# A change to a kernel

A Trainium2 kernel in raw Bass. Each change is traced through the code before it is run; then its result is given, and at the end why.

## The inputs

From the reference program:

~~~python
kernel_name = 'mk_hybrid_d1_jaxref_r8_d9f480'
~~~

The reference program's inputs, by name, type and shape:

~~~text
L0_attn_a_x: float32 [1, 2048, 128]
L0_attn_a_W_Q: float32 [128, 128]
L0_attn_a_W_K: float32 [128, 128]
L0_attn_a_W_V: float32 [128, 128]
L0_attn_a_W_O: float32 [128, 128]
L0_attn_b_w_qkv: float32 [384, 128]
L0_attn_b_w_out: float32 [128, 128]
L0_ffn_W_r: float32 [128, 128]
L0_ffn_W_k: float32 [128, 128]
L0_ffn_W_v: float32 [128, 128]
L0_ffn_mu_r: float32 [128]
L0_ffn_mu_k: float32 [128]
~~~

## The kernel

This version passes the check below. Parts that the changes do not touch are left out, as marked.

~~~python
from contextlib import ExitStack
from collections import namedtuple
from itertools import zip_longest
from math import factorial, floor
import numpy as np
import concourse.bass as bass
from concourse import mybir
F32 = mybir.dt.float32
BF16 = mybir.dt.bfloat16
F32R = mybir.dt.float32r
I32 = mybir.dt.int32
ALU = mybir.AluOpType
ACT = mybir.ActivationFunctionType
AX = mybir.AxisListType
P = 128
T = 2048
D = 128
H = 16
HD = D // H
TILES = T // P
CH = 512
NCH = T // CH
TPC = CH // P
G = H // 4
PAIRS = H // 2
EPS = 1e-5
HALVES = 2
PRODUCTS = HALVES * HALVES
POS_ROWS = 4
CONST_ROWS = POS_ROWS + HALVES
STRIDE, PROD_ROW, SHIFT_ROW = 8, 4, 56
SIDE = 64
BOUND = 30.0
SHIFT = -32.0
UNDERFLOW = 104.0
FAR_GROUPS = 2
LOG2_E, LN2_HIGH, LN2_LOW = 1.4426950408889634, 0.693359375, -2.12194440054690583e-4
TO_INTEGER = 1.5 * 2.0 ** 23
LEAST = -87.0
V1 = HD + 1
WARM_UP = 1
KEEP = 4
W_Q, W_K, W_V, W_O, W_R, W_KK, W_VV, W_QKV, W_OUT, MU_R, MU_K = (
    0, 128, 256, 384, 512, 640, 768, 896, 1280, 1408, 1409)
N_W = 1410
W_FIRST = W_O
C_ID, C_SAME, C_TRI, C_BLK, C_HM, C_CQ, C_SQ, C_CK, C_SK = 0, 128, 256, 384, 512, 528, 656, 784, 912
N_C = 1040
C_FIRST = C_BLK
B_ID, B_TRI = 0, 128
N_B = 256
def program(nc, x_in, w_in, c_in, cb_in, krow_in, qrow_in, out):
    with ExitStack() as ctx:
        def sb(name, shape, dt):
            return ctx.enter_context(nc.sbuf_tensor(name, shape, dt))
        def sem(name):
            return ctx.enter_context(nc.semaphore(name))
        ps = ctx.enter_context(nc.psum_tensor("ps", [P, 8, CH], F32))
        probs = sb("probs", [P, 3 * 4 * CH], F32)
        x = sb("x", [P, TILES, D], F32)
        vaug = sb("vaug", [P, TILES, H * V1], F32)
        ot = sb("ot", [P, CH], F32)
        o_inv = sb("o_inv", [P, 4 * TPC], F32)
        att = sb("att", [P, NCH * CH], F32)
        w = sb("w", [P, N_W], F32)
        cs = sb("cs", [P, N_C], F32)
        cb = sb("cb", [P, N_B], BF16)
        stats = sb("stats", [P, NCH, TPC, 6], F32)
        mv = sb("mv", [P, NCH, TPC, 2], F32)
        veps = sb("veps", [P, NCH, TPC], F32)
        rstd = sb("rstd", [P, NCH, TPC], F32)
        negmean = sb("negmean", [P, NCH, TPC], F32)
        shift_by = sb("shift_by", [P, NCH, TPC], F32)
        neghalf = sb("neghalf", [P, TPC], F32)
        gram = sb("gram", [P, 3, P], F32)
        fourth = sb("fourth", [P, 1], F32)
        largest = sb("largest", [1, 1], F32)
        flag = sb("flag", [1, 1], I32)
        warm = sb("warm", [P, 2], F32)
        far = sb("far", [P, (NCH - 1) * FAR_GROUPS, 4 * TPC, V1], F32)
        summed = sb("summed", [P, 4 * TPC, V1], F32)
        negmax = sb("negmax", [P, H * TILES], F32)
        omu = sb("omu", [P, 2], F32)
        rden = sb("rden", [P, TILES * H], F32)
        parts_last = sb("parts_last", [P, 2, HALVES, CH], F32)
        with ExitStack() as rows:
            def row_tensor(name):
                return rows.enter_context(nc.sbuf_tensor(name, [P, PAIRS, CH], F32R))
            qr = [row_tensor(f"qr{n}") for n in range(NCH)]
            kr = [row_tensor(f"kr{n}") for n in range(NCH - 1)]
            with nc.sbuf_tensor("parts_mid", [P, 2, 2, HALVES, CH], F32) as parts_mid:
                pass
            kr.append(row_tensor(f"kr{NCH - 1}"))
        parts = [[att[:, 0:CH], att[:, 3 * CH:4 * CH]], [att[:, CH:2 * CH], att[:, 2 * CH:3 * CH]]]
        parts = [parts] + [[[z[:, m, i, :] for i in range(HALVES)] for m in range(2)] for z in (parts_mid[:, 0], parts_mid[:, 1], parts_last)]
        scr = sb("scr", [P, 16 * T], F32)
        xt_a = probs[:, 0:T]
        xh_a = probs[:, T:2 * T]
        xt_f = scr[:, 2 * T:3 * T + 1]
        area = [scr[:, T * i:T * (i + 1)] for i in range(2)] + [scr[:, T * i + 8:T * (i + 1) + 8] for i in range(3, 14)]
        (att_t, xh, prev_r, mix_rt, mix_k, relu_k, kact, gate_r, spare, xt_b, q_tmp, qft, prev_k) = area
        k_rot, k_exp, k_relu, k_feat = gate_r, spare, relu_k, kact
        q_rot, q_exp, q_relu, q_feat = prev_r, prev_k, mix_rt, mix_k
        heads_out = mix_k
        k_tmp = att_t
        vb = scr[:, 14 * T + 8:14 * T + 8 + TILES * (D + 1)].rearrange("p (t n) -> p t n", t=TILES)
        kvb = scr[:, 15 * T + CH:15 * T + CH + D + H]
        w_mu = negmax[:, :].rearrange("p (i n) -> p i n", i=2)
        nmt = probs[:, 0:2 * P].rearrange("p (a q) -> p a q", a=2)
        far_x, far_n, far_p, far_probs = (probs[:, 2 * CH * i:2 * CH * (i + 1)].rearrange("p (h q) -> p h q", h=2) for i in range(1, 5))
        far_ot = probs[:, 10 * CH:11 * CH]
        nmp = probs[:, 2 * P:6 * P].rearrange("p (a i q) -> p a i q", a=2, i=HALVES)
        kc = nc.dram_tensor("kc", [NCH, 2, PAIRS, CONST_ROWS, CH], F32, kind="Internal").ap()
        qc = nc.dram_tensor("qc", [NCH, 2, PAIRS, CONST_ROWS, CH], F32, kind="Internal").ap()
        ms = nc.dram_tensor("ms", [2, P, HALVES, P], F32, kind="Internal").ap()
        def sems(names):
            return [sem(s) for s in names.split()]
        x_loaded = [sem(f"x_loaded{n}") for n in range(NCH)]
        x_again = [sem(f"x_again{n}") for n in range(NCH)]
        rows_loaded = [[[sem(f"{m}_rows_loaded{n}_{side}") for side in range(2)] for m in "qk"] for n in range(NCH)]
        const_loaded = [[sem(f"{m}_const_loaded{n}") for m in "qk"] for n in range(NCH)]
        const_copied = [sem(f"const_copied{n}") for n in range(2)]
        first_zeroed, half_zeroed, zeroed = sems("first_zeroed half_zeroed zeroed")
        w_loaded, w_rest, c_loaded, c_rest, cb_loaded, stored = sems("w_loaded w_rest c_loaded c_rest cb_loaded stored")
        ln1_ready = [sem(f"ln1_ready{n}") for n in range(NCH)]
        pool_ready, dve_step = sems("pool_ready dve_step")
        ln_var, ln_rstd, ln_shift, xh_ready, xt_psum, xt_ready = (
            [sem(f"{s}{i}") for i in range(4)] for s in ("ln_var", "ln_rstd", "ln_shift", "xh_ready", "xt_psum", "xt_ready"))
        qk_psum, v_psum, hi_ready, parts_ready, vaug_ready = sems("qk_psum v_psum hi_ready parts_ready vaug_ready")
        v_ready = [sem(f"v_ready{i}") for i in range(2)]
        gram_psum, gram_ready, turns_psum, fourth_ready, bound_psum, flag_ready, branched = sems(
            "gram_psum gram_ready turns_psum fourth_ready bound_psum flag_ready branched")
        g_scores, g_max, g_turned, g_parts, g_stored, g_rows, g_step = sems(
            "g_scores g_max g_turned g_parts g_stored g_rows g_step")
        far_scores, far_exp, far_sums, far_turned, far_kept = sems("far_scores far_exp far_sums far_turned far_kept")
        s_done, exp_done, mask_done, pv_done, ot_ready, o_recip, o_norm = sems(
            "s_done exp_done mask_done pv_done ot_ready o_recip o_norm")
        att_ready, y_psum, y_added = sems("att_ready y_psum y_added")
        mu_ready, shifted, mixed, fk_psum, fr_psum, relu_ready, gate_ready, kact_ready, fv_psum, f_added = sems(
            "mu_ready shifted mixed fk_psum fr_psum relu_ready gate_ready kact_ready fv_psum f_added")
        bq_psum, bk_psum, bv_psum, rot_parts_q, rot_parts_k, bv_ready, rot_ready, rot_last, feat_act, feat_ready, qft_psum, qft_ready, kv_psum, kv_ready = sems(
            "bq_psum bk_psum bv_psum rot_parts_q rot_parts_k bv_ready rot_ready rot_last feat_act feat_ready qft_psum qft_ready kv_psum kv_ready")
        n_psum, n_ready, nt_psum, nt_ready, y2_psum, y2_added = sems("n_psum n_ready nt_psum nt_ready y2_psum y2_added")
        ident = cs[:, C_ID:C_ID + P]
        block = ctx.enter_context(nc.Block())
        def live(c, pair, kb):
            reach = floor((2 * BOUND + UNDERFLOW) * 2.0 ** (pair + 1)) + 1
            return max(0, P * kb - CH * c), min(CH, P * (kb + 1) - 1 + reach - CH * c)
        def pair_blocks(c, pair):
            diagonal = [(TPC * c + j, *live(c, pair, TPC * c + j)) for j in range(TPC)]
            diagonal[0] = (TPC * c, 0, CH)
            full = [(kb, *live(c, pair, kb)) for kb in range(TPC * c) if live(c, pair, kb)[1] > 0]
            if not full:
                return diagonal
            mixed_in = min(TPC - 1, len(full))
            order = [b for pair_of in zip(diagonal, full[:mixed_in]) for b in pair_of]
            return order + diagonal[mixed_in:] + full[mixed_in:]
        def far_blocks(c, pair):
            near = {kb: w1 for kb, _, w1 in pair_blocks(c, pair)}
            return [(kb, near.get(kb, 0)) for kb in range(TPC * (c + 1)) if near.get(kb, 0) < CH]
        Unit = namedtuple("Unit", "c g i lane n last blocks masked step masks")
        ORDER = ((1, 1), (1, 2), (1, 3), (0, 0), (0, 1), (0, 2), (0, 3), (1, 0), (2, 1), (2, 2), (2, 3), (2, 0), (3, 1), (3, 2), (3, 0), (3, 3))
        def units_of(group, lane):
            c, g = group
            both = list(zip_longest(*(pair_blocks(c, 2 * g + u) for u in range(2))))
            return [(c, g, i, lane, i == len(both) - 1, blocks) for i, blocks in enumerate(both)]
        plan = []
        for k, group in enumerate(ORDER):
            units = units_of(group, k % 2)
            for c, g, i, lane, last, blocks in units:
                diagonal = all(b and b[0] >= TPC * c for b in blocks)
                steps_before, masks_before = (plan[-1].step + sum(b is not None for b in plan[-1].blocks),
                                              plan[-1].masks + plan[-1].masked) if plan else (0, 0)
                plan.append(Unit(c, g, i, lane, len(plan), last, blocks, diagonal, steps_before, masks_before))
        ends = [unit for unit in plan if unit.last]
        place = {(unit.c, unit.g): k for k, unit in enumerate(ends)}
        TURN, SCALE = 1, 2
        X_BACK = 8
        DONE_AT, TAKEN_AT = 8, 9
        ASIDE = {9: (0, 0), 10: (0, 1), 12: (0, 2), 13: (1, 0), 14: (1, 1), 15: (1, 2)}
        ASIDES = 3
        assert all(ends[k].i >= TAKEN_AT for k in ASIDE)
        assert all(b.n - a.n >= SCALE for a, b in zip(ends, ends[1:]))
        STEPS = plan[-1].step + sum(b is not None for b in plan[-1].blocks)
        def step_of(unit, u):
            return unit.step + (u if unit.blocks[0] else 0)
        def steps_with(unit):
            return unit.step + sum(b is not None for b in unit.blocks)
        def in_x(unit):
            return unit.n % 4 == 1 and place[unit.c, unit.g] < X_BACK
        def probs_slot(unit):
            i = unit.n
            if in_x(unit):
                return x[:, :, :].rearrange("p t d -> p (t d)").rearrange("p (h q) -> p h q", h=4)
            if i % 4 == 1:
                return parts_last[:, :, :, :].rearrange("p m i q -> p (m i) q")
            k = (0, 0, 1, 2)[i % 4]
            return probs[:, k * 4 * CH:(k + 1) * 4 * CH].rearrange("p (h q) -> p h q", h=4)
        def at_least(eng, s, count):
            if count > 0:
                eng.wait_ge(s, count)
        def cols(n):
            return slice(CH * n, CH * (n + 1))
        def tiles(n):
            return slice(TPC * n, TPC * (n + 1))
        def ln_apply(engine, waits, l, n, dst):
            waits.wait_ge(ln_rstd[l], n + 1)
            for j in range(TPC):
                ins = engine.tensor_scalar(dst[:, P * j:P * (j + 1)], x[:, TPC * n + j, :], negmean[:, n, j:j + 1],
                                           rstd[:, n, j:j + 1], ALU.add, ALU.mult)
            ins.then_inc(xh_ready[l] if l != LN1 else ln1_ready[n], 1)
        def each(*stages):
            for stage in stages:
                for n in range(NCH):
                    stage(n)
        def in_turn(*stages):
            for n in range(NCH + len(stages) - 1):
                for i, stage in enumerate(stages):
                    if stage and 0 <= n - i < NCH:
                        stage(n - i)
        def but_first(stage):
            return lambda n: stage(n) if n else None
        def trail(first, second):
            for n in range(NCH + 1):
                if n < NCH:
                    first(n)
                if n:
                    second(n - 1)
        def low(n):
            return n
        def high(n):
            return 4 + n
        LN1, LN2, LN3, LN4 = range(4)
        ROW_LOADS = 16 * PRODUCTS
        CONST_LOADS = 16 * 2 * 2
        ZEROED = {(1, 1): 1, (0, 0): 2, (2, 1): 3, (2, 0): 4, (3, 0): 5, (3, 1): 6}
        @block.sync
        def _(sp):
            xd = x_in.rearrange("(t p) d -> p t d", p=P)
            def load_x(n):
                sp.dma_start(x[:, tiles(n), :], xd[:, tiles(n), :]).then_inc(x_loaded[n], 16)
            def wait_zeroed(n, m, sides):
                if (n, m) == (0, 1):
                    sp.wait_ge(first_zeroed, 1)
                elif (n, m) == (1, 0):
                    for side in sides:
                        sp.wait_ge(*((first_zeroed, 2), (half_zeroed, 1))[side])
                else:
                    sp.wait_ge(zeroed, ZEROED[n, m])
            def constant_rows(n, m):
                dst, src = ((qr, qc), (kr, kc))[m]
                sp.wait_ge(const_copied[0 if (n, m) in FIRST else 1], 48)
                wait_zeroed(n, m, (0, 1))
                for s in range(2):
                    for a, rows in ((0, slice(0, POS_ROWS)), (SHIFT_ROW, slice(POS_ROWS, CONST_ROWS))):
                        a += SIDE * s
                        sp.dma_start(dst[n][a:a + rows.stop - rows.start, :, :].bitcast(F32),
                                     src[n, s, :, rows].rearrange("j r t -> r j t")).then_inc(const_loaded[n][m], 16)
            def product_rows(n, m, side):
                dst, order = ((qr, (0, 1, 0, 1)), (kr, (0, 0, 1, 1)))[m]
                wait_zeroed(n, m, (side,))
                for i, ready in enumerate((hi_ready, parts_ready)):
                    sp.wait_ge(ready, 2 * n + m + 1)
                    for r in range(PRODUCTS):
                        if order[r] == i:
                            sp.dma_start(dst[n][PROD_ROW + r:P:STRIDE, PAIRS // 2 * side:PAIRS // 2 * (side + 1), :].bitcast(F32),
                                         parts[n][m][i][SIDE * side:SIDE * (side + 1), :]).then_inc(rows_loaded[n][m][side], 16)
            def copy_constants(i, a, b, m):
                dst, src = ((qc, qrow_in), (kc, krow_in))[m]
                sp.dma_start(dst[a:b].rearrange("n s j r t -> (n s j) (r t)"),
                             src[a:b].rearrange("n j t -> (n j) t")).then_inc(const_copied[i], 16)
            FIRST = ((0, 1), (1, 0), (1, 1))
            load_x(0)
            sp.dma_start(w[:, 0:W_FIRST], w_in[:, 0:W_FIRST]).then_inc(w_loaded, 16)
            sp.dma_start(cs[:, 0:C_FIRST], c_in[:, 0:C_FIRST]).then_inc(c_loaded, 16)
            load_x(1)
            for n, m in FIRST:
                copy_constants(0, n, n + 1, m)
            for n in range(2, NCH):
                load_x(n)
            sp.dma_start(cb[:, :], cb_in.bitcast(BF16)).then_inc(cb_loaded, 16)
            for n, m in FIRST:
                constant_rows(n, m)
            for n, m in FIRST:
                product_rows(n, m, 0)
            sp.wait_ge(branched, 1)
            for n, m in FIRST:
                product_rows(n, m, 1)
            copy_constants(1, 0, 1, 0)
            copy_constants(1, 2, NCH, 0)
            copy_constants(1, 2, NCH, 1)
            for n, m in ((0, 0), (2, 0), (2, 1)):
                constant_rows(n, m)
                for side in range(2):
                    product_rows(n, m, side)
            sp.dma_start(cs[:, C_FIRST:N_C], c_in[:, C_FIRST:N_C]).then_inc(c_rest, 16)
            sp.dma_start(w[:, W_FIRST:N_W], w_in[:, W_FIRST:N_W]).then_inc(w_rest, 16)
            for m in range(2):
                constant_rows(NCH - 1, m)
                for side in range(2):
                    product_rows(NCH - 1, m, side)
            sp.wait_ge(flag_ready, 1)
            small = sp.value_load(flag[0:1, 0:1], min_val=0, max_val=1)
            with sp.If(small == 0):
                for n in range(NCH):
                    sp.wait_ge(const_loaded[n][0], CONST_LOADS)
                sp.wait_ge(g_parts, 2)
                sp.dma_start(ms.rearrange("a p i q -> p a (i q)"), nmp.rearrange("p a i q -> p a (i q)")).then_inc(g_stored, 16)
                sp.wait_ge(g_stored, 16)
                for s in range(2):
# ... lines 311 to 327 left out
            def rstd_of(l, n):
                pool.wait_ge(ln_var[l], n + 1)
                nc.gpsimd.tensor_tensor(rstd[:, n], veps[:, n], neghalf[:], ALU.pow).then_inc(ln_rstd[l], 1)
            def shift_of(l, n):
                rstd_of(l, n)
                pool.wait_ge(ln_rstd[l], n + 1)
                nc.gpsimd.tensor_tensor(shift_by[:, n], negmean[:, n], rstd[:, n], ALU.mult).then_inc(ln_shift[l], 1)
            def shift(f, n):
                pool.wait_ge(xt_ready[(LN2, LN4)[f]], n + 1)
                nc.gpsimd.tensor_scalar(prev_r[:, cols(n)], xt_f[:, cols(n)], omu[:, 0:1], 0.0, ALU.mult, ALU.add).then_inc(shifted, 1)
            def turned_qk(n):
                for s, (a, b) in enumerate(((q_rot, q_tmp), (k_rot, k_tmp))):
                    pool.wait_ge((rot_parts_q, rot_parts_k)[s], n + 1)
                    nc.gpsimd.tensor_tensor(a[:, cols(n)], a[:, cols(n)], b[:, cols(n)], ALU.add).then_inc(rot_ready, 1)
# ... lines 342 to 363 left out
        def _(act):
# ... lines 365 to 369 left out
            def turned(psum, ready, n, bank, dst):
                act.wait_ge(psum, n + 1)
                nc.scalar.copy(dst, ps[:, bank, :]).then_inc(ready, 1)
            def take_high(n, s):
                act.wait_ge(qk_psum, 2 * n + s + 1)
                nc.scalar.activation(parts[n][s][0].bitcast(F32R), ps[:, 4 + 2 * s + n % 2, :], ACT.Copy,
                                     scale=(float(HD) ** -0.5, 1.0)[s]).then_inc(hi_ready, 1)
            def take_xt(n):
                turned(xt_psum[LN1], xt_ready[LN1], n, 0, xt_a[:, cols(n)])
            def take_values(n):
                act.wait_ge(v_psum, n + 1)
                act.wait_ge(vaug_ready, 1)
                nc.scalar.copy(vaug[:, tiles(n), 0:H * V1].rearrange("p t (h v) -> p t h v", h=H)[:, :, :, 0:HD],
                               ps[:, 2 + n % 2, :].rearrange("p (t h v) -> p t h v", t=TPC, h=H)).then_inc(v_ready[n % 2], 1)
# ... lines 384 to 394 left out
            def exps(unit):
                slot = probs_slot(unit)
                act.wait_ge(pv_done, unit.n + 1)
                if unit.n == min(other.n for other in plan if other.n % 4 == 1 and not in_x(other)):
                    for m in range(2):
                        for side in range(2):
# ... lines 401 to 410 left out
            def ln_act(l, n):
                act.wait_ge(ln_shift[l], 1 if l == LN2 else n + 1)
                for j in range(TPC):
                    t = TPC * n + j
                    ins = nc.scalar.activation(xh[:, P * t:P * (t + 1)], x[:, t, :], ACT.Identity,
                                               bias=shift_by[:, n, j:j + 1], scale=rstd[:, n, j:j + 1])
                ins.then_inc(xh_ready[l], 1)
            def load_table(f):
                nc.scalar.activation(warm[:, 0:1], neghalf[:, 0:1], f)
            def relu(f, n):
                act.wait_ge(fk_psum, NCH * f + n + 1)
                nc.scalar.activation(relu_k[:, cols(n)], ps[:, high(n), :], ACT.Relu).then_inc(relu_ready, 1)
            def gate(f, n):
                act.wait_ge(fr_psum, NCH * f + n + 1)
                nc.scalar.activation(gate_r[:, cols(n)], ps[:, low(n), :], ACT.Sigmoid).then_inc(gate_ready, 1)
            def take_v(n):
                act.wait_ge(bv_psum, n + 1)
                nc.scalar.copy(vb[:, tiles(n), 0:D], ps[:, high(n), :].rearrange("p (t d) -> p t d", t=TPC)).then_inc(bv_ready, 1)
            def feature_parts(s, n):
                src, e, r = ((q_rot, q_exp, q_relu), (k_rot, k_exp, k_relu))[s]
                act.wait_ge(*((rot_ready, 2 * n + s + 1) if n < NCH - 1 else (rot_last, s + 1)))
                nc.scalar.activation(e[:, cols(n)], src[:, cols(n)], ACT.Exp).then_inc(feat_act, 1)
                nc.scalar.activation(r[:, cols(n)], src[:, cols(n)], ACT.Relu).then_inc(feat_act, 1)
            def turned_f(f, n):
                l = (LN2, LN4)[f]
                turned(xt_psum[l], xt_ready[l], n, low(n), xt_f[:, 1 + CH * n:1 + CH * (n + 1)])
            def turned_b(n):
                turned(xt_psum[LN3], xt_ready[LN3], n, low(n), xt_b[:, cols(n)])
# ... lines 439 to 456 left out
            turned_b(3)
            trail(lambda n: [feature_parts(s, n) for s in range(2)], take_v)
            each(lambda n: turned(qft_psum, qft_ready, n, low(n), qft[:, cols(n)]),
                 lambda n: turned(nt_psum, nt_ready, n, low(n), att_t[:, cols(n)]))
            load_table(ACT.Sigmoid)
            in_turn(lambda n: ln_act(LN4, n), lambda n: turned_f(1, n), lambda n: relu(1, n), lambda n: gate(1, n))
        @block.vector
        def _(dve):
            steps = [0]
            def then(ins):
                steps[0] += 1
                ins.then_inc(dve_step, 1)
                dve.wait_ge(dve_step, steps[0])
            def ln_stats(l, n):
                for j in range(TPC):
                    steps[0] += 1
                    nc.vector.bn_stats(stats[:, n, j, :], x[:, TPC * n + j, :]).then_inc(dve_step, 1)
                for j in range(TPC):
                    dve.wait_ge(dve_step, steps[0] - TPC + 1 + j)
                    ins = nc.vector.bn_aggr(mv[:, n, j, :], stats[:, n, j, :])
                then(ins)
                nc.vector.tensor_scalar(negmean[:, n], mv[:, n, :, 0], -1.0, None, ALU.mult)
                nc.vector.tensor_scalar(veps[:, n], mv[:, n, :, 1], EPS, None, ALU.add).then_inc(ln_var[l], 1)
            def ln1_stats(n):
                dve.wait_ge(x_loaded[n], 16)
                ln_stats(LN1, n)
            def ln1_apply(n):
                if n % 2 == 0:
                    ln_apply(nc.vector, dve, LN1, n, xh_a[:, cols(n)])
            def low_half(n, s):
                dve.wait_ge(hi_ready, 2 * n + s + 1)
                nc.vector.scalar_tensor_tensor(parts[n][s][1], ps[:, 4 + 2 * s + n % 2, :], (float(HD) ** -0.5, 1.0)[s],
                                               parts[n][s][0], ALU.mult, ALU.subtract).then_inc(parts_ready, 1)
            def take_values(n):
                dve.wait_ge(v_psum, n + 1)
                nc.vector.tensor_copy(vaug[:, tiles(n), 0:H * V1].rearrange("p t (h v) -> p t h v", h=H)[:, :, :, 0:HD],
                                      ps[:, 2 + n % 2, :].rearrange("p (t h v) -> p t h v", t=TPC, h=H)).then_inc(v_ready[n % 2], 1)
            def bound(step):
                if step == 0:
                    dve.wait_ge(gram_psum, 1)
                    for i in range(2):
                        ins = nc.vector.tensor_tensor(gram[:, i, :], ps[:, 1, P * i:P * (i + 1)], cs[:, C_SAME:C_SAME + P], ALU.mult)
                    ins.then_inc(gram_ready, 1)
                if step == 1:
                    dve.wait_ge(turns_psum, 1)
                    then(nc.vector.tensor_copy(gram[:, 2, :], ps[:, 1, 0:P]))
                    then(nc.vector.tensor_tensor(gram[:, 2, :], ps[:, 1, P:2 * P], gram[:, 2, :], ALU.mult))
                    nc.vector.tensor_reduce(fourth[:, :], gram[:, 2, :], AX.X, ALU.add).then_inc(fourth_ready, 1)
                if step == 2:
                    dve.wait_ge(bound_psum, 1)
                    then(nc.vector.tensor_reduce(largest[:, :], ps[0:1, 1, 0:P], AX.X, ALU.max))
                    nc.vector.tensor_scalar(flag[0:1, 0:1], largest[:, :], (BOUND * float(HD) ** 0.5 / D) ** 4, None,
                                            ALU.is_le).then_inc(flag_ready, 1)
            nc.vector.memset(vaug[:, :, :].rearrange("p t (h v) -> p t h v", h=H)[:, :, :, HD:V1], 1.0).then_inc(vaug_ready, 1)
            nc.vector.memset(qr[1].bitcast(F32)[:, PAIRS // 2:, :], 0.0).then_inc(half_zeroed, 1)
            ln1_stats(0)
            ln1_apply(0)
            dve.wait_ge(c_loaded, 16)
            ln1_stats(1)
            ln1_stats(2)
            bound(0)
            ln1_stats(3)
            for s in range(2):
                low_half(0, s)
            ln1_apply(2)
            bound(1)
            for n in range(1, NCH):
                low_half(n, 0)
                low_half(n, 1)
                if n == 1:
                    bound(2)
                if n % 2:
                    take_values(n)
            dve.wait_ge(flag_ready, 1)
            small = dve.value_load(flag[0:1, 0:1], min_val=0, max_val=1)
            with dve.If(small == 0):
                nc.vector.memset(rden[:, 0:1], 0.0).then_inc(g_max, 2)
                for qb in range(TILES):
                    for h in range(H):
                        dve.wait_ge(g_scores, H * qb + h + 1)
                        column = P * (h % 2) + 32 * (qb // TPC) + TPC * (h // 2) + qb % TPC
                        nc.vector.tensor_reduce(negmax[:, column:column + 1],
                                                ps[:, 4 * (h % 2):4 * (h % 2) + 4, :].rearrange("p b n -> p (b n)")[:, 0:(qb + 1) * P],
                                                AX.X, ALU.max, negate=True).then_inc(g_max, 1)
                for a in range(2):
                    dve.wait_ge(g_turned, a + 1)
                    nc.vector.tensor_scalar(nmt[:, a, :], ps[:, a, 0:P], SHIFT, None, ALU.add).then_inc(g_step, 1)
                    dve.wait_ge(g_step, 2 * a + 1)
                    nc.vector.tensor_copy(nmp[:, a, 0, :].bitcast(F32R), nmt[:, a, :]).then_inc(g_step, 1)
                    dve.wait_ge(g_step, 2 * a + 2)
                    nc.vector.tensor_tensor(nmp[:, a, 1, :], nmt[:, a, :], nmp[:, a, 0, :], ALU.subtract).then_inc(g_parts, 1)
                dve.wait_ge(pool_ready, 2)
                done, g_steps = [0, 0], [4]
                def go(ins):
                    g_steps[0] += 1
                    ins.then_inc(g_step, 1)
                    dve.wait_ge(g_step, g_steps[0])
                for c in range(1, NCH):
                    for g in range(FAR_GROUPS):
                        nc.vector.memset(far_probs[:, 0, :], 0.0).then_inc(far_exp, 1)
                        for u in range(2):
                            for _, w1 in far_blocks(c, 2 * g + u):
                                done[0] += 1
                                dve.wait_ge(far_scores, done[0])
                                y, n, p, e = (z[:, :, w1:CH] for z in (far_x, far_n, far_p, far_probs))
                                go(nc.vector.tensor_scalar(y, ps[:, 0:2, w1:CH], LEAST, None, ALU.max))
                                go(nc.vector.tensor_scalar(n, y, LOG2_E, TO_INTEGER, ALU.mult, ALU.add))
                                go(nc.vector.tensor_scalar(n, n, -TO_INTEGER, None, ALU.add))
                                go(nc.vector.scalar_tensor_tensor(y, n, -LN2_HIGH, y, ALU.mult, ALU.add))
                                go(nc.vector.scalar_tensor_tensor(y, n, -LN2_LOW, y, ALU.mult, ALU.add))
                                go(nc.vector.tensor_scalar(p, y, 1.0 / factorial(8), None, ALU.mult))
                                for k in range(7, 0, -1):
                                    go(nc.vector.scalar_tensor_tensor(p, p, 1.0 / factorial(k), y, ALU.add, ALU.mult))
                                go(nc.vector.tensor_scalar(n.bitcast(I32), n, 127.0, 2.0 ** 23, ALU.add, ALU.mult))
                                nc.vector.scalar_tensor_tensor(e, p, 1.0, n, ALU.add, ALU.mult).then_inc(far_exp, 1)
                        done[1] += 1
                        dve.wait_ge(far_sums, done[1])
                        nc.vector.transpose(far_ot, ps[:, 6, :]).then_inc(far_turned, 1)
                        dve.wait_ge(far_turned, done[1])
                        nc.vector.tensor_copy(far[:, FAR_GROUPS * (c - 1) + g],
                                              far_ot.rearrange("p (b r) -> p b r", r=32)[:, :, 0:V1]).then_inc(far_kept, 1)
                dve.wait_ge(far_kept, done[1])
            dve.wait_ge(pool_ready, 2)
            def turn_sums(k):
                dve.wait_ge(pv_done, 4 + ends[k].n + 1)
                at_least(dve, o_norm, k)
                nc.vector.transpose(ot[:], ps[:, 6 + ends[k].lane, :]).then_inc(ot_ready, 1)
            def scale(k):
                c, g = ends[k].c, ends[k].g
                for m in range(2):
                    if k == (place[0, 0], 0)[m]:
                        for side in range(2):
                            dve.wait_ge(rows_loaded[0][m][side], ROW_LOADS)
                dve.wait_ge(ot_ready, k + 1)
                sums = ot[:, :].rearrange("p (b r) -> p b r", r=32)
                if c > 0 and g < FAR_GROUPS:
                    then(nc.vector.tensor_tensor(summed[:], sums[:, :, 0:V1], far[:, FAR_GROUPS * (c - 1) + g], ALU.add))
                    sums = summed
                nc.vector.reciprocal(o_inv[:], sums[:, :, HD]).then_inc(o_recip, 1)
                dve.wait_ge(o_recip, k + 1)
                nc.vector.tensor_tensor(att[:, cols(c)].rearrange("p (b r) -> p b r", r=32)[:, :, HD * g:HD * (g + 1)], sums[:, :, 0:HD],
                                        o_inv[:].unsqueeze(2).broadcast_to([P, 4 * TPC, HD]), ALU.mult).then_inc(o_norm, 1)
                if k == max(place[c, i] for i in range(G)):
                    dve.wait_ge(o_norm, k + 1)
                    nc.vector.transpose(att_t[:, cols(c)], att[:, cols(c)]).then_inc(att_ready, 1)
            def add_y(n, bank):
                dve.wait_ge(x_again[n], 16)
                dve.wait_ge(y_psum, n + 1)
                nc.vector.tensor_tensor(x[:, tiles(n), :], ps[:, bank, :].rearrange("p (t d) -> p t d", t=TPC), x[:, tiles(n), :],
                                        ALU.add).then_inc(y_added, 1)
                dve.wait_ge(y_added, n + 1)
                ln_stats(LN2, n)
            def mixes(n, bank):
                dve.wait_ge(xt_psum[LN2], n + 1)
                nc.vector.tensor_copy(xt_f[:, 1 + CH * n:1 + CH * (n + 1)], ps[:, bank, :]).then_inc(xt_ready[LN2], 1)
                dve.wait_ge(xt_ready[LN2], n + 1)
                now, last = xt_f[:, 1 + CH * n:1 + CH * (n + 1)], xt_f[:, cols(n)]
                nc.vector.tensor_scalar(prev_r[:, cols(n)], last, omu[:, 0:1], None, ALU.mult)
                then(nc.vector.tensor_scalar(mix_k[:, cols(n)], last, omu[:, 1:2], None, ALU.mult))
                then(nc.vector.scalar_tensor_tensor(mix_k[:, cols(n)], now, w[:, MU_K:MU_K + 1], mix_k[:, cols(n)], ALU.mult, ALU.add))
                nc.vector.scalar_tensor_tensor(mix_rt[:, cols(n)], now, w[:, MU_R:MU_R + 1], prev_r[:, cols(n)],
                                               ALU.mult, ALU.add).then_inc(mixed, 1)
            def weights_of_mixes():
                dve.wait_ge(c_rest, 16)
                dve.wait_ge(w_rest, 16)
                then(nc.vector.tensor_scalar(omu[:, :], w[:, MU_R:MU_K + 1], -1.0, 1.0, ALU.mult, ALU.add))
                nc.vector.memset(xt_f[:, 0:1], 0.0)
                nc.vector.tensor_scalar(w_mu[:, 0], w[:, W_KK:W_KK + D], w[:, MU_K:MU_K + 1], None, ALU.mult)
                nc.vector.tensor_scalar(w_mu[:, 1], w[:, W_KK:W_KK + D], omu[:, 1:2], None, ALU.mult).then_inc(mu_ready, 1)
            def aside(k):
                turn, n = ASIDE[k]
                bank = 6 + 1 - ends[k].lane
                if turn:
                    mixes(n, bank)
                else:
                    if n == 0:
                        weights_of_mixes()
                    add_y(n, bank)
                    ln_apply(nc.vector, dve, LN2, n, xh[:, cols(n)])
            def follow(unit):
                if unit.masked:
                    w0 = unit.blocks[0][1]
                    slot = probs_slot(unit)[:, :, w0:w0 + P]
                    dve.wait_ge(exp_done, 3 + steps_with(unit))
                    nc.vector.tensor_tensor(slot, slot, cs[:, C_TRI:C_TRI + P].unsqueeze(1).broadcast_to([P, 4, P]),
                                            ALU.min).then_inc(mask_done, 1)
                for k, end in enumerate(ends):
                    if unit.n == end.n + TURN:
                        turn_sums(k)
                    if unit.n == end.n + SCALE:
                        scale(k)
                if place[unit.c, unit.g] in ASIDE and unit.i == TAKEN_AT:
                    aside(place[unit.c, unit.g])
            for unit in plan:
                follow(unit)
            turn_sums(len(ends) - 1)
            scale(len(ends) - 1)
            nc.vector.memset(vb[:, :, D:D + 1], 1.0)
            def mix_r(f, n):
                dve.wait_ge(shifted, f + (n + 1 if f else 1))
                nc.vector.scalar_tensor_tensor(mix_rt[:, cols(n)], xt_f[:, 1 + CH * n:1 + CH * (n + 1)], w[:, MU_R:MU_R + 1],
                                               prev_r[:, cols(n)], ALU.mult, ALU.add).then_inc(mixed, 1)
            def k_squared(f, n):
                dve.wait_ge(relu_ready, NCH * f + n + 1)
                nc.vector.scalar_tensor_tensor(kact[:, cols(n)], ps[:, high(n), :], 0.0, relu_k[:, cols(n)],
                                               ALU.max, ALU.mult).then_inc(kact_ready, 1)
            def add_mix(f, n, l):
                dve.wait_ge(gate_ready, NCH * f + n + 1)
                dve.wait_ge(fv_psum, NCH * f + n + 1)
                then(nc.vector.tensor_tensor(gate_r[:, cols(n)], ps[:, high(n), :], gate_r[:, cols(n)], ALU.mult))
                nc.vector.tensor_tensor(x[:, tiles(n), :], x[:, tiles(n), :], gate_r[:, cols(n)].rearrange("p (t d) -> p t d", t=TPC),
                                        ALU.add).then_inc(f_added, 1)
                if l is not None:
                    dve.wait_ge(f_added, NCH * f + n + 1)
                    ln_stats(l, n)
            def rope(s, n):
                rot, tmp_all, bank, c_cos, c_sin = ((q_rot, q_tmp, high(n), C_CQ, C_SQ), (k_rot, k_tmp, low(n), C_CK, C_SK))[s]
                dve.wait_ge((bq_psum, bk_psum)[s], n + 1)
                a = ps[:, bank, :].rearrange("p (t h e) -> p t h e", t=TPC, h=H)
                cos, sin = (cs[:, c0 + HD * TPC * n:c0 + HD * TPC * (n + 1)].rearrange("p (t e) -> p t e", t=TPC).unsqueeze(2)
                            for c0 in (c_cos, c_sin))
                r, tmp = (z[:, cols(n)].rearrange("p (t h e) -> p t h e", t=TPC, h=H) for z in (rot, tmp_all))
                e = HD // 2
                nc.vector.tensor_tensor(r, a, cos.broadcast_to([P, TPC, H, HD]), ALU.mult)
                nc.vector.tensor_tensor(tmp[:, :, :, 0:e], a[:, :, :, e:], sin[:, :, :, 0:e].broadcast_to([P, TPC, H, e]), ALU.mult)
                nc.vector.tensor_tensor(tmp[:, :, :, e:], a[:, :, :, 0:e], sin[:, :, :, e:].broadcast_to([P, TPC, H, e]),
                                        ALU.mult).then_inc((rot_parts_q, rot_parts_k)[s], 1)
                if n == NCH - 1:
                    dve.wait_ge((rot_parts_q, rot_parts_k)[s], NCH)
                    nc.vector.tensor_tensor(rot[:, cols(n)], rot[:, cols(n)], tmp_all[:, cols(n)], ALU.add).then_inc(rot_last, 1)
            def features(n):
                for s, (e, r, feat) in enumerate(((q_exp, q_relu, q_feat), (k_exp, k_relu, k_feat))):
                    dve.wait_ge(feat_act, 4 * n + 2 * s + 2)
                    nc.vector.scalar_tensor_tensor(feat[:, cols(n)], e[:, cols(n)], 1.0, r[:, cols(n)],
                                                   ALU.min, ALU.add).then_inc(feat_ready, 1)
            for n in range(ASIDES):
                k_squared(0, n)
            add_y(3, high(3))
            for n in range(ASIDES):
                add_mix(0, n, LN3)
            mix_r(0, 3)
            k_squared(0, 3)
            rope(0, 0)
            rope(1, 0)
            add_mix(0, 3, LN3)
            for n in range(1, NCH + 2):
                if n < NCH:
                    rope(0, n)
                    rope(1, n)
                if n >= 2:
                    features(n - 2)
            dve.wait_ge(kv_psum, 1)
            nc.vector.tensor_tensor(kvb[:, 0:D], ps[:, high(0), 0:D], cs[:, C_BLK:C_BLK + D], ALU.mult)
            nc.vector.tensor_scalar(kvb[:, D:D + H], cs[:, C_HM:C_HM + H], ps[:, high(0), D:D + 1], None, ALU.mult).then_inc(kv_ready, 1)
            def divide(n):
                dve.wait_ge(n_psum, n + 1)
                sums = ps[:, 2 * n:2 * n + 2, :].rearrange("p b (u m) -> p (b u) m", u=2)
                inv = rden[:, TPC * H * n:TPC * H * (n + 1)].rearrange("p (t h) -> p t h", h=H)
                then(nc.vector.tensor_scalar(inv, sums[:, :, D:D + H], 1e-6, None, ALU.max))
                then(nc.vector.reciprocal(inv, inv))
                nc.vector.tensor_tensor(heads_out[:, cols(n)].rearrange("p (t h v) -> p t h v", t=TPC, v=HD),
                                        sums[:, :, 0:D].rearrange("p t (h v) -> p t h v", v=HD),
                                        inv.unsqueeze(3).broadcast_to([P, TPC, H, HD]), ALU.mult).then_inc(n_ready, 1)
            def add_y2(n):
                dve.wait_ge(y2_psum, n + 1)
                nc.vector.tensor_tensor(x[:, tiles(n), :], ps[:, high(n), :].rearrange("p (t d) -> p t d", t=TPC), x[:, tiles(n), :],
                                        ALU.add).then_inc(y2_added, 1)
                dve.wait_ge(y2_added, n + 1)
                ln_stats(LN4, n)
            each(divide,
                 add_y2)
            trail(lambda n: (mix_r(1, n), k_squared(1, n)), lambda n: add_mix(1, n, None))
        @block.tensor
        def _(pe):
            def turn(src, bank, done):
                for j in range(TPC):
                    ins = nc.tensor.transpose(ps[:, bank, P * j:P * (j + 1)], src[:, P * j:P * (j + 1)], ident)
                ins.then_inc(done, 1)
            def natural(bank, src, c0):
                for j in range(TPC):
                    ins = nc.tensor.matmul(ps[:, bank, P * j:P * (j + 1)], src[:, P * j:P * (j + 1)], w[:, c0:c0 + D],
                                           start=True, stop=True)
                return ins
            def turn_ln1(n):
                pe.wait_ge(ln1_ready[n], 1)
                at_least(pe, xt_ready[LN1], n)
                turn(xh_a[:, cols(n)], 0, xt_psum[LN1])
            def query_or_key(n, s):
                pe.wait_ge(xt_ready[LN1], n + 1)
                if n >= 2:
                    pe.wait_ge(parts_ready, 2 * (n - 2) + s + 1)
                nc.tensor.matmul(ps[:, 4 + 2 * s + n % 2, :], w[:, (W_Q, W_K)[s]:(W_Q, W_K)[s] + D], xt_a[:, cols(n)],
                                 start=True, stop=True).then_inc(qk_psum, 1)
            def values(n):
                at_least(pe, v_ready[n % 2], n // 2)
                natural(2 + n % 2, xt_a[:, cols(n)], W_V).then_inc(v_psum, 1)
            def gram_products():
                for i, c0 in enumerate((W_Q, W_K)):
                    ins = nc.tensor.matmul(ps[:, 1, P * i:P * (i + 1)], w[:, c0:c0 + D], w[:, c0:c0 + D], start=True, stop=True)
                ins.then_inc(gram_psum, 1)
            def fourth_powers():
                pe.wait_ge(gram_ready, 1)
                for i in range(2):
                    ins = nc.tensor.matmul(ps[:, 1, P * i:P * (i + 1)], gram[:, i, :], gram[:, 1 - i, :], start=True, stop=True)
                ins.then_inc(turns_psum, 1)
            def sum_of_heads():
                pe.wait_ge(fourth_ready, 1)
                nc.tensor.matmul(ps[0:1, 1, 0:P], fourth[:, :], cs[:, C_SAME:C_SAME + P], start=True, stop=True).then_inc(bound_psum, 1)
# ... lines 765 to 770 left out
            def wait_rows(n, m, side):
                if (n, m, side) not in rows_seen:
                    rows_seen.add((n, m, side))
                    pe.wait_ge(const_loaded[n][m], CONST_LOADS)
                    pe.wait_ge(rows_loaded[n][m][side], ROW_LOADS)
            def keep_clock(count, bank):
                for _ in range(count):
                    nc.tensor.matmul(ps[:, bank, 0:2 * P], cb[:, B_ID:B_ID + P], cb[:, 0:2 * P], start=True, stop=True)
            def turn_ahead(n):
                if n + 1 < NCH:
                    turn_ln1(n + 1)
# ... lines 782 to 799 left out
            with pe.If(small == 0):
# ... lines 801 to 809 left out
                for qb in range(TILES):
                    for h in range(H):
                        a, j = SIDE * (h % 2), h // 2
                        pe.wait_ge(g_max, H * qb + h + 1)
                        for k0 in range(0, (qb + 1) * P, CH):
                            k1 = min(k0 + CH, (qb + 1) * P)
                            bank = 4 * (h % 2) + k0 // CH
                            nc.tensor.matmul(ps[:, bank, 0:k1 - k0],
# ... lines 818 to 867 left out
            def weigh(unit):
                if unit.i == 0:
                    ended = [place[e.c, e.g] for e in ends if e.lane == unit.lane and e.n < unit.n]
                    if ended:
                        pe.wait_ge(ot_ready, 1 + max(ended))
                    if place[unit.c, unit.g] - 1 in ASIDE:
                        turn, n = ASIDE[place[unit.c, unit.g] - 1]
                        pe.wait_ge((y_added, xt_ready[LN2])[turn], n + 1)
                pe.wait_ge(exp_done, 3 + steps_with(unit))
# ... lines 877 to 886 left out
            def aside(unit):
                k = place[unit.c, unit.g]
                if k not in ASIDE or unit.i != DONE_AT:
                    return
                turn_it, n = ASIDE[k]
                pe.wait_ge(ot_ready, k)
                pe.wait_ge(*((att_ready, n + 1), (xh_ready[LN2], n + 1))[turn_it])
# ... lines 894 to 914 left out
            def stage(ready, free):
                for s, count in (ready, free):
                    at_least(pe, s, count)
            def project(n):
                stage((att_ready, n + 1), (ot_ready, G * NCH) if n == 3 else (exp_done, 3 + STEPS))
                natural(high(n), att_t[:, cols(n)], W_O).then_inc(y_psum, 1)
            def turn_ln2(n):
                stage((xh_ready[LN2], n + 1), (exp_done, 3 + STEPS))
                turn(xh[:, cols(n)], low(n), xt_psum[LN2])
            def mix_k_in(f, n):
                stage((xt_ready[(LN2, LN4)[f]], n + 1), ((y_added, y2_added)[f], n + 1))
                if f == 0 and n < ASIDES:
                    stage((mixed, n + 1), (exp_done, 3 + STEPS))
                    nc.tensor.matmul(ps[:, high(n), :], w[:, W_KK:W_KK + D], mix_k[:, cols(n)], start=True, stop=True).then_inc(fk_psum, 1)
                    return
                pe.wait_ge(mu_ready, 1)
                for i in range(2):
                    ins = nc.tensor.matmul(ps[:, high(n), :], w_mu[:, i], xt_f[:, CH * n + 1 - i:CH * (n + 1) + 1 - i],
                                           start=(i == 0), stop=(i == 1))
                ins.then_inc(fk_psum, 1)
            def mix_r_in(f, n):
                stage((mixed, NCH * f + n + 1), (xt_ready[(LN2, LN4)[f]], n + 1))
                ins = natural(low(n), mix_rt[:, cols(n)], W_R)
                ins.then_inc(fr_psum, 1)
            def mix_out(f, n):
                stage((kact_ready, NCH * f + n + 1), (kact_ready, NCH * f + n + 1))
                natural(high(n), kact[:, cols(n)], W_VV).then_inc(fv_psum, 1)
            def turn_ln3(n):
                stage((xh_ready[LN3], n + 1), (gate_ready, n + 1))
                turn(xh[:, cols(n)], low(n), xt_psum[LN3])
            def q_b(n):
                stage((xt_ready[LN3], n + 1), (f_added, n + 1))
                natural(high(n), xt_b[:, cols(n)], W_QKV).then_inc(bq_psum, 1)
            def k_b(n):
                stage((xt_ready[LN3], n + 1), (xt_ready[LN3], n + 1))
                natural(low(n), xt_b[:, cols(n)], W_QKV + D).then_inc(bk_psum, 1)
            def v_b(n):
                stage((xt_ready[LN3], n + 1), (rot_parts_q, n + 1))
                natural(high(n), xt_b[:, cols(n)], W_QKV + 2 * D).then_inc(bv_psum, 1)
            def turn_q(n):
                stage((feat_ready, 2 * n + 1), (rot_parts_k, n + 1))
                turn(q_feat[:, cols(n)], low(n), qft_psum)
            def summarize(n):
                stage((feat_ready, 2 * n + 2), (bv_ready, n + 1))
                for j in range(TPC):
                    t = TPC * n + j
                    ins = nc.tensor.matmul(ps[:, high(0), 0:D + 1], k_feat[:, P * t:P * (t + 1)], vb[:, t, :],
                                           start=(t == 0), stop=(t == TILES - 1))
                if n == NCH - 1:
                    ins.then_inc(kv_psum, 1)
            def numerators(n):
                stage((kv_ready, 1), (qft_ready, NCH))
                for j in range(TPC):
                    t = TPC * n + j
                    ins = nc.tensor.matmul(ps[:, t // 2, t % 2 * (CH // 2):t % 2 * (CH // 2) + D + H], qft[:, P * t:P * (t + 1)],
                                           kvb[:, 0:D + H], start=True, stop=True)
                ins.then_inc(n_psum, 1)
            def turn_heads(n):
                stage((n_ready, n + 1), (n_ready, n // 2 + 1))
                turn(heads_out[:, cols(n)], low(n), nt_psum)
            def project_b(n):
                stage((nt_ready, n + 1), (n_ready, high(n) // 2 + 1))
                natural(high(n), att_t[:, cols(n)], W_OUT).then_inc(y2_psum, 1)
            def turn_ln4(n):
                stage((xh_ready[LN4], n + 1), (nt_ready, n + 1))
                turn(xh[:, cols(n)], low(n), xt_psum[LN4])
            def mix_rv(f, n):
                mix_r_in(f, n)
                mix_out(f, n)
            def qk_b(n):
                q_b(n)
                k_b(n)
# ... lines 987 to 1014 left out
    def high(a):
        return (np.ascontiguousarray(a, f).view(np.uint32) & np.uint32(0xFFFFF000)).view(f)
    def bits(a):
        return (np.ascontiguousarray(a, f).view(np.uint32) >> np.uint32(16)).astype(np.uint16)
# ... lines 1019 to 1043 left out
def kernel(L0_attn_a_x, L0_attn_a_W_Q, L0_attn_a_W_K, L0_attn_a_W_V, L0_attn_a_W_O, L0_attn_b_w_qkv, L0_attn_b_w_out,
# ... lines 1045 to 1060 left out
    args = [nc.dram_tensor(name, a.shape, mybir.dt.from_np(a.dtype), kind="ExternalInput").ap() for name, a in arrays.items()]
    out = nc.dram_tensor("out_y", (T, D), F32, kind="ExternalOutput").ap()
# ... lines 1063 to 1066 left out
~~~

## The check

Each version is built for the chip and then run in the instruction-level simulator with its race detector on. The run must end, and the outputs must be finite and agree with the reference within bounds. A version can fail by a data race, a semaphore race, a deadlock, NaN or inf, wrong values, a read of memory that it has not written, or a refusal by the build. The simulator fills memory that was never written with NaN and refuses most reads of bytes that still belong to an earlier tile.

## Change 1, to the kernel above

~~~diff
--- before.py
+++ after.py
@@ -159,7 +159,7 @@
             near = {kb: w1 for kb, _, w1 in pair_blocks(c, pair)}
             return [(kb, near.get(kb, 0)) for kb in range(TPC * (c + 1)) if near.get(kb, 0) < CH]
         Unit = namedtuple("Unit", "c g i lane n last blocks masked step masks")
-        ORDER = ((1, 1), (1, 2), (1, 3), (0, 0), (0, 1), (0, 2), (0, 3), (1, 0), (2, 1), (2, 2), (2, 3), (2, 0), (3, 1), (3, 2), (3, 0), (3, 3))
+        ORDER = ((1, 1), (1, 2), (0, 1), (1, 3), (0, 2), (2, 1), (0, 3), (2, 2), (0, 0), (2, 3), (1, 0), (3, 1), (2, 0), (3, 2), (3, 0), (3, 3))
         def units_of(group, lane):
             c, g = group
             both = list(zip_longest(*(pair_blocks(c, 2 * g + u) for u in range(2))))
@@ -177,7 +177,7 @@
         TURN, SCALE = 1, 2
         X_BACK = 8
         DONE_AT, TAKEN_AT = 8, 9
-        ASIDE = {9: (0, 0), 10: (0, 1), 12: (0, 2), 13: (1, 0), 14: (1, 1), 15: (1, 2)}
+        ASIDE = {9: (0, 0), 11: (0, 1), 12: (1, 0), 13: (0, 2), 14: (1, 1), 15: (1, 2)}
         ASIDES = 3
         assert all(ends[k].i >= TAKEN_AT for k in ASIDE)
         assert all(b.n - a.n >= SCALE for a, b in zip(ends, ends[1:]))
@@ -584,7 +584,7 @@
             def scale(k):
                 c, g = ends[k].c, ends[k].g
                 for m in range(2):
-                    if k == (place[0, 0], 0)[m]:
+                    if k == (min(place[0, i] for i in range(G)), 0)[m]:
                         for side in range(2):
                             dve.wait_ge(rows_loaded[0][m][side], ROW_LOADS)
                 dve.wait_ge(ot_ready, k + 1)
~~~

### Trace

1. The diff, hunk by hunk.
 - `ORDER`: the sixteen (chunk, group) pairs are permuted. This moves `plan`, `ends`, `place`, lanes (`k % 2`, so PSUM banks 6 and 7), `probs_slot`, and the moments when qr/kr chunks are last read.
 - `ASIDE`: places become 9, 11, 12, 13, 14, 15. This moves DVE `add_y`, `ln_apply`, `mixes`, `weights_of_mixes` and the matching PE work.
 - `scale`: the wait on `rows_loaded[0][0]` moves from place (0,0) to the least place of chunk 0.

2. Do the builder asserts hold? New places: 0 (1,1), 1 (1,2), 2 (0,1), 3 (1,3), 4 (0,2), 5 (2,1), 6 (0,3), 7 (2,2), 8 (0,0), 9 (2,3), 10 (1,0), 11 (3,1), 12 (2,0), 13 (3,2), 14 (3,0), 15 (3,3). For (2,0), pair 1 has reach 657. Block kb is live if 128(kb+1)+656 > 1024, so kb = 2..7. Six full blocks plus four diagonal ones make ten, and the last i is 9, which meets `TAKEN_AT`. (3,0) also gives ten. The shortest groups have four units, so ends lie at least 4 apart against `SCALE` = 2. Both asserts pass.

3. Does `att_ready` still count chunks in order? Last places are chunk 0 at 8, chunk 1 at 10, chunk 2 at 12, chunk 3 at 15. `scale(8)`, `scale(10)` and `scale(12)` run at unit 1 of groups 9, 11 and 13. The asides there wait for `att_ready` 1, 2 and 3 at unit 8. The turning asides 12, 14 and 15 need `xh_ready[LN2]` 1, 2 and 3, from asides 9, 11 and 13. No cycle appears.

4. Third hunk: `parts[0][0]` is `att[:, 0:CH]` and `att[:, 3 * CH:4 * CH]`; `parts[0][1]` is the middle half. The first `scale` writes chunk 1 columns after waiting for m=1 at k=0. Chunk 0 is first written at k=2, now the place where m=0 is awaited; chunk 3 comes at 11. The `min(place[0, i] ...)` line closes this.

5. What memory do asides share with the query rows? The eight row tensors are PAIRS*CH = 4096 = 2T floats each, and `scr` is opened after `rows` is closed, with 16T floats. Taking the released space in order, qr0 is scr 0..2T, qr1 is 2T..4T, qr2 is 4T..6T. So `att_t` and `xh` lie in qr0, `xt_f = scr[:, 2 * T:3 * T + 1]` starts on qr1, and `mix_rt` starts 8 floats into qr2.

6. qr0: the first `att_t` write is in `scale(8)`, after the last chunk 0 group has been weighed (`turn_sums` waits `pv_done`). `xh` follows at 9. Both are clear of live rows.

7. qr1: is anything written before chunk 1 ends? `aside(9)` has n == 0, so it calls `weights_of_mixes()`, which runs `nc.vector.memset(xt_f[:, 0:1], 0.0)`. That is scr column 2T, namely `qr1[:, 0, 0]`: pair 0, first query of chunk 1. Group (1,0) reads pair 0, but now stands at place 10. Formerly it stood at 7, before the first aside.

8. Is that memset ordered against those score reads? It runs at unit 9 of group 9, whose twelve units have masks at 0, 2, 4 and 6. DVE has waited for `exp_done` of unit 6, `c_rest`, `w_rest` and its own steps; none proves that group 10 has scored. In the other direction, PE waits for `y_added` 1 in `weigh` at group 10 unit 0. But that same `weigh` waits `exp_done, 3 + steps_with(unit)`, so the scores of that unit, block (4, 0, CH), had to precede it. They read `qr1[:, 0, 0]` with no printed wait on the memset. The `score` body is left out, so an extra wait there is not visible. The architecture page of the Trainium skill says engines run in parallel and only semaphores order them.

9. Later blocks of pair 0, full kb 1..3, include column 0 too. Those scored after `y_added` would read the zeroed query: finite but wrong scores.

10. qr2: `mixes(0)` at place 12 writes `mix_rt` cols 0, scr 4T+8..4T+520, covering pair 0 from column 8 and eight columns of pair 1, while (2,0) is at its last unit. The `xt_psum` wait helps if unit 9's scores were issued before the transpose. The tensor page of the Trainium skill says matmuls complete in program order; the issue position is in left-out lines, so this stays open.

11. Forecast: the unordered DVE memset of `xt_f[:, 0:1]` against the PE reads of `qr1` by group (1,0) should be met first, as a data race. If some hidden wait ordered it, a zeroed query would give wrong values instead. Semaphore counts and asserts look sound.

Verdict before the run: it fails with a data race (chance of passing: 4 in 100).

### Result

The version failed with a data race.

~~~text
RaceCondition: Single-core race (core 0)
READ(qr1) without proper synchronization with prior op WRITE(scr) which is DVE instruction #139, but this READ is only synchronized with DVE instructions through #137.
Prior Instruction I-3584 : DVE Memset wait:S[dve_step]>=26 out=[dt.float32@scr_set+4096:[[32768, 128], [1, 1]]] mode=Const constant=0 
Current Instruction I-6562 :  PE Matmult wait:S[exp_done]>=153 out=[dt.float32@ps_set+2048:[[4096, 128], [1, 512]]] in=[dt.float32r@qr1_set:[[4096, 64], [1, 512]], dt.float32r@kr1_set:[[4096, 64], [1, 128]]] start_tensor_calc=True stop_tensor_calc=True tile_size=(64, 128) tile_position=(0, 0) 
~~~

## Trying a fix

Steps 7 to 9 found it: DVE #139 zeroes `scr`+4096, which is `qr1[:, 0, 0]`, before the Matmult waiting on `exp_done` 153 reads it. A repair must zero after group (1,0). Step 10's `mix_rt` write over `qr2` likewise lacks a visible wait on (2,0)'s scores.

~~~diff
--- before.py
+++ after.py
@@ -609,4 +609,7 @@
             def mixes(n, bank):
                 dve.wait_ge(xt_psum[LN2], n + 1)
+                if n == 0:
+                    dve.wait_ge(exp_done, 3 + steps_with(ends[place[2, 0]]))
+                    nc.vector.memset(xt_f[:, 0:1], 0.0)
                 nc.vector.tensor_copy(xt_f[:, 1 + CH * n:1 + CH * (n + 1)], ps[:, bank, :]).then_inc(xt_ready[LN2], 1)
                 dve.wait_ge(xt_ready[LN2], n + 1)
@@ -621,5 +624,4 @@
                 dve.wait_ge(w_rest, 16)
                 then(nc.vector.tensor_scalar(omu[:, :], w[:, MU_R:MU_K + 1], -1.0, 1.0, ALU.mult, ALU.add))
-                nc.vector.memset(xt_f[:, 0:1], 0.0)
                 nc.vector.tensor_scalar(w_mu[:, 0], w[:, W_KK:W_KK + D], w[:, MU_K:MU_K + 1], None, ALU.mult)
                 nc.vector.tensor_scalar(w_mu[:, 1], w[:, W_KK:W_KK + D], omu[:, 1:2], None, ALU.mult).then_inc(mu_ready, 1)
~~~

At place 12 the memset follows every chunk 1 score through `xt_psum` and `exp_done`, and the `xt_ready` wait covers it before `last` reads column 0. The new `exp_done` count covers the last unit of (2,0), so `mix_rt` is ordered too. That unit's exponentials need no later DVE work, so no cycle is visible. The risk left is a hidden fault of the new order in left-out SP, ACT or Pool lines. Chance of passing: 82 in 100.

The patched version passed the check.

The pass confirms that zeroing at place 12, behind the `xt_psum` and `exp_done` waits, cures the reported race; the patched version was not run on a chip. Whether the added `exp_done` wait is needed rests on left-out lines. It waits for the last exponentials of (2,0), where the hazard needs only its score reads, so it may be more order than needed. It may give up the overlap of `mixes(0)` with those exponentials; `ORDER`, `ASIDE` and the `scale` hunk stay.

## Why change 1 failed

The deciding rule is the one on the Trainium skill's architecture page: engines run in parallel and only semaphores order them. Before the change, (1,0) stood at place 7, and `turn_sums(7)`, waiting on `pv_done`, put its reads before the memset in the first aside. A chip could be harmed too: the memset does not wait for these reads, and a score read after it takes a zeroed query. Wrong values were not run.

The trace in hindsight. Steps 7 and 8 decided it, and they hold.

Step 8 left the `score` body open; the result shows no wait there that orders the reported read after the memset or before it. Step 10's doubt about `mix_rt` over qr2 rested on left-out lines. The patched version adds a wait for it, so its pass does not tell whether that write was ordered already.

To carry over. When a reordering moves the last reader of a buffer whose space is reused under another name, list every write to its bytes under the new name, one-column memsets included, and check that a wait puts each after that reader.
